# A change to a kernel

A Trainium2 kernel in Tile for eight cores. Each change is traced through the code before it is run; then its result is given, and at the end why.

## The inputs

From the reference program:

~~~python
kernel_name = 'mk_perceiver_d1_seqx_r4_1cd5a0'
~~~

The reference program's inputs, by name, type and shape, before any split over the cores:

~~~text
x: bfloat16 [4, 64, 256]
ctx_512: bfloat16 [4, 1024, 128]
L0_xattn_Wq: bfloat16 [256, 1024]
L0_xattn_Wk: bfloat16 [128, 1024]
L0_xattn_Wv: bfloat16 [128, 1024]
L0_xattn_Wo: bfloat16 [1024, 256]
L0_xattn_bo: bfloat16 [256]
L0_attn_k: bfloat16 [2048, 256]
L0_attn_v: bfloat16 [2048, 256]
L0_ffn_router_w: bfloat16 [8, 256]
L0_ffn_w1: bfloat16 [8, 256, 1024]
L0_ffn_b1: bfloat16 [8, 1024]
L0_ffn_w2: bfloat16 [8, 1024, 256]
L0_ffn_b2: bfloat16 [8, 256]
~~~

## The kernel

This version passes the check below.

~~~python
import math
from concourse import mybir
import concourse.bass as bass
from concourse.masks import make_identity
BF = mybir.dt.bfloat16
F32 = mybir.dt.float32
AF = mybir.ActivationFunctionType
ALU = mybir.AluOpType
AX = mybir.AxisListType
ET = mybir.EngineType
C8 = ("core_a", "core_b", "hbm")
GROUP = [list(range(8))]
DEN_MAX = 1e20
def input_shard_spec():
    return {
        "x": (("core_a", "core_b"), "hbm", None),
        "ctx_512": (("core_a", "core_b"), None, None),
        "L0_attn_k": (C8, None),
        "L0_attn_v": (C8, None),
        "L0_ffn_w1": (C8, None, None),
        "L0_ffn_b1": (C8, None),
        "L0_ffn_w2": (C8, None, None),
        "L0_ffn_b2": (C8, None),
    }
def kernel(tc, ins, outs):
    nc = tc.nc
    out = outs[0]
    with tc.sbuf_pool(name="sb", bufs=1) as sb, \
         tc.sbuf_pool(name="wk2", bufs=3) as wk, \
         tc.tile_pool(name="psM", bufs=3, space=bass.MemoryType.PSUM) as psM, \
         tc.tile_pool(name="psX", bufs=1, space=bass.MemoryType.PSUM) as psX, \
         tc.manual_schedule(engines={ET.PE, ET.DVE, ET.Activation, ET.Pool}):
        psS_cm = tc.tile_pool(name="psS", bufs=2, space=bass.MemoryType.PSUM)
        psS = psS_cm.__enter__()
        def pm(shape, dt=F32):
            return psM.tile(shape, dt, tag="m", name="m")
        def gather(dst, src, **kw):
            with tc.collective(replica_groups=GROUP, shared_outs=[dst], sems=1) as cc:
                (r,) = cc.sems
                inc = cc.remote_dma_broadcast_einops(dst, src, remote_sem=r, **kw)
                cc.wait_inc(r, inc, acquire=[dst])
        nc.scalar.preload_act_table_set("natural_log_exp_and_others")
        x_sb = sb.tile([32, 256], BF, name="x_sb")
        nc.sync.dma_start(out=x_sb[:], in_=ins["x"][0])
        ksh = sb.tile([128, 2, 256], BF, name="ksh")
        nc.sync.dma_start(out=ksh[:], in_=ins["L0_attn_k"][:, :].rearrange("(p a) c -> p a c", p=128))
        wqv = ins["L0_xattn_Wq"][:, :].rearrange("(a p) c -> p a c", p=128)
        wq = sb.tile([128, 2, 1024], BF, name="wq")
        nc.sync.dma_start(out=wq[:, :, 0:512], in_=wqv[:, :, 0:512])
        wks = sb.tile([128, 1024], BF, name="wks")
        nc.sync.dma_start(out=wks[:, 0:512], in_=ins["L0_xattn_Wk"][:, 0:512])
        ctx = sb.tile([128, 8, 128], BF, name="ctx")
        ctxv = ins["ctx_512"][0].rearrange("(p a) c -> p a c", p=128)
        for h in range(2):
            nc.sync.dma_start(out=ctx[:, 4 * h:4 * h + 4], in_=ctxv[:, 4 * h:4 * h + 4])
        nc.sync.dma_start(out=wks[:, 512:1024], in_=ins["L0_xattn_Wk"][:, 512:1024])
        nc.sync.dma_start(out=wq[:, :, 512:1024], in_=wqv[:, :, 512:1024])
        vsh = sb.tile([128, 2, 256], BF, name="vsh")
        nc.sync.dma_start(out=vsh[:], in_=ins["L0_attn_v"][:, :].rearrange("(p a) c -> p a c", p=128))
        wv = sb.tile([128, 1024], BF, name="wv")
        nc.sync.dma_start(out=wv[:], in_=ins["L0_xattn_Wv"][:, :])
        wo = sb.tile([128, 8, 256], BF, name="wo")
        nc.sync.dma_start(out=wo[:], in_=ins["L0_xattn_Wo"][:, :].rearrange("(a p) c -> p a c", p=128))
        wr = sb.tile([8, 256], BF, name="wr")
        nc.sync.dma_start(out=wr[:], in_=ins["L0_ffn_router_w"][:, :])
        w1 = sb.tile([128, 2, 1024], BF, name="w1")
        onesb = sb.tile([128, 512], BF, name="onesb")
        nc.vector.memset(onesb[:], 1.0)
        eps = sb.tile([128, 1], F32, name="eps")
        nc.vector.memset(eps[:], 1e-5)
        idb = sb.tile([128, 128], BF, name="idb")
        make_identity(nc, idb[:])
        hello = sb.tile([1, 8], BF, name="hello")
        nc.vector.memset(hello[:], 0.0)
        hello_all = sb.tile([1, 8, 8], BF, name="hello_all")
        gs = sb.tile([128, 64], BF, name="gs")
        kT = sb.tile([128, 8, 2, 2, 128], BF, name="kT")
        kTv = kT[:].rearrange("p r c a n -> p r (c a n)")
        G = sb.tile([128, 2, 256], BF, name="G")
        Gv = G[:].rearrange("p a (s f) -> p (a s) f", f=64)
        gp = sb.tile([128, 2, 256], BF, name="gp")
        gpv = gp[:].rearrange("p a (s f) -> p (a s) f", f=64)
        cc_cm = tc.collective(replica_groups=GROUP, shared_outs=[hello_all[:]], sems=1)
        cc = cc_cm.__enter__()
        (rh,) = cc.sems
        inc_h = cc.remote_dma_broadcast_einops(hello_all[:], hello[:], remote_sem=rh, repeat="R p f -> S p R f")
        b1 = sb.tile([128, 1024], BF, name="b1")
        nc.gpsimd.memset(b1[:], 0.0)
        nc.sync.dma_start(out=b1[0:1], in_=ins["L0_ffn_b1"][:, :])
        idf = sb.tile([128, 128], F32, name="idf")
        xpad = sb.tile([128, 256], BF, name="xpad")
        nc.gpsimd.memset(xpad[:], 0.0)
        nc.sync.dma_start(out=xpad[32:33], in_=ins["L0_xattn_bo"][:].unsqueeze(0))
        selx = sb.tile([128, 32], BF, name="selx")
        b2 = sb.tile([128, 256], BF, name="b2")
        qbd = sb.tile([128, 8, 2, 32], BF, name="qbd")
        nc.vector.memset(qbd[:], 0.0)
        meanb = sb.tile([128, 128], BF, name="meanb")
        nc.vector.memset(meanb[:], 1.0 / 256)
        nmeanb = sb.tile([128, 128], BF, name="nmeanb")
        nc.vector.memset(nmeanb[:], -1.0 / 256)
        mhalf = sb.tile([32, 1], F32, name="mhalf")
        nc.vector.memset(mhalf[:], -0.5)
        ctx1 = sb.tile([128, 8, 130], BF, name="ctx1")
        nc.vector.memset(ctx1[:, :, 128:130], 1.0)
        nc.vector.tensor_copy(selx[:], idb[:, 0:32])
        nc.vector.memset(selx[32:33], 1.0)
        dr = sb.tile([128, 2, 32], BF, name="dr")
        nc.vector.memset(dr[:], 0.0)
        ln8 = sb.tile([128, 1], F32, name="ln8")
        nc.vector.memset(ln8[:], -math.log(8.0))
        nc.vector.memset(b2[:], 0.0)
        nc.sync.dma_start(out=b2[0:1], in_=ins["L0_ffn_b2"][:, :])
        junk = [psX.tile([128, 512], F32, tag="x", name="junk")]
        def warm(n, cols=128):
            for _ in range(n):
                nc.tensor.matmul(junk[0][:, 0:cols], lhsT=onesb[:, 0:128], rhs=onesb[:, 0:cols], start=True, stop=True)
        warm(18)
        st = sb.tile([32, 6], F32, name="st")
        nc.vector.bn_stats(st[:], x_sb[:])
        mv = sb.tile([32, 2], F32, name="mv")
        nc.vector.bn_aggr(mv[:], st[:])
        nc.vector.tensor_scalar(dr[0:32, 0], idb[0:32, 0:32], mv[:, 1:2], None, op0=ALU.mult)
        xn = sb.tile([32, 256], BF, name="xn")
        nc.vector.tensor_scalar(xn[:], x_sb[:], mv[:, 0:1], None, op0=ALU.subtract)
        nc.vector.scalar_tensor_tensor(dr[0:32, 1], idb[0:32, 0:32], mv[:, 1:2], dr[0:32, 0], op0=ALU.mult, op1=ALU.subtract)
        lv1 = sb.tile([128, 32], F32, name="lv1")
        rb1 = sb.tile([128, 32], F32, name="rb1")
        kmean = sb.tile([128, 2], F32, name="kmean")
        kc = sb.tile([128, 2, 256], BF, name="kc")
        nc.scalar.activation(kc[:, 0], ksh[:, 0], AF.Copy, scale=-1.0 / 256, accum_out=kmean[:, 0:1])
        ksum = sb.tile([128, 1], F32, name="ksum")
        nc.vector.tensor_reduce(ksum[:], ksh[:, 1], axis=AX.X, op=ALU.add)
        wkT = sb.tile([128, 8, 128], BF, name="wkT")
        qp = sb.tile([128, 512], BF, name="qp")
        xnT = sb.tile([128, 2, 32], BF, name="xnT")
        ctxT = sb.tile([128, 8, 128], BF, name="ctxT")
        def wk_transpose(p0, p1, copy):
            wk_ps = pm([128, p1 - p0, 128], BF)
            for p in range(p0, p1):
                nc.tensor.transpose(wk_ps[:, p - p0, :], wks[:, p * 128:(p + 1) * 128], idb[:])
            copy(wkT[:, p0:p1], wk_ps[:])
        def q_heads(p0, p1, step=4):
            q_ps = pm([128, p1 - p0, 32])
            for p in range(p0, p1):
                for a in range(2):
                    nc.tensor.matmul(q_ps[:, p - p0, :], lhsT=wq[:, a, p * 128:(p + 1) * 128], rhs=xnT[:, a, :], start=(a == 0), stop=(a == 1))
            for u0 in range(0, p1 - p0, step):
                us = slice(u0, u0 + step)
                ds = slice(p0 + u0, p0 + u0 + step)
                for a in range(2):
                    hs = slice(64 * a, 64 * a + 64)
                    nc.vector.tensor_tensor(qbd[hs, ds, a, :], q_ps[hs, us], rb1[hs].unsqueeze(1).to_broadcast([64, step, 32]), op=ALU.mult)
        def q_fold(p0, p1, step=4):
            qp_ps = pm([128, p1 - p0, 64])
            for p in range(p0, p1):
                nc.tensor.matmul(qp_ps[:, p - p0, :], lhsT=wkT[:, p, :], rhs=qbd[:, p].rearrange("k a t -> k (a t)"),
                                 start=True, stop=True)
            for u in range(p0, p1, step):
                nc.vector.tensor_copy(qp[:, u * 64:(u + step) * 64], qp_ps[:, u - p0:u - p0 + step].rearrange("k p t -> k (p t)"))
        def ctx_transpose(a0, a1, ct_ps, copy):
            for a in range(a0, a1):
                nc.tensor.transpose(ct_ps[:, a - a0, :], ctx[:, a, :], idb[:])
            copy(ctxT[:, a0:a1], ct_ps[:])
        xnT_ps = pm([128, 2, 32], BF)
        for a in range(2):
            nc.tensor.transpose(xnT_ps[:, a, :], xn[:, a * 128:(a + 1) * 128], idb[0:32, 0:32])
        nc.vector.tensor_copy(xnT[:], xnT_ps[:])
        rb1_ps = pm([128, 32])
        for i in range(2):
            nc.tensor.matmul(rb1_ps[:], lhsT=onesb[:, 0:128], rhs=dr[:, i], start=(i == 0), stop=(i == 1))
        nc.scalar.activation(lv1[:], rb1_ps[:], AF.Ln, bias=eps[:], scale=1.0)
        nc.scalar.activation(rb1[:], lv1[:], AF.Exp, bias=ln8[:], scale=-0.5)
        warm(4)
        nc.gpsimd.tensor_scalar(kmean[:, 1:2], ksum[:], -1.0 / 256, None, op0=ALU.mult)
        nc.gpsimd.tensor_scalar(kc[:, 0], ksh[:, 0], kmean[:, 0:1], None, op0=ALU.add)
        nc.scalar.activation(kc[:, 1], ksh[:, 1], AF.Identity, bias=kmean[:, 1:2], scale=1.0)
        nc.gpsimd.tensor_copy(ctx1[:, :, 0:128], ctx[:])
        nc.gpsimd.tensor_copy(xpad[0:32], x_sb[:])
        q_heads(0, 4)
        wk_transpose(0, 2, nc.scalar.copy)
        wk_transpose(2, 4, nc.vector.tensor_copy)
        ctx_transpose(0, 4, psS.tile([128, 4, 128], BF, tag="s", name="ct"), nc.scalar.copy)
        q_fold(0, 4)
        ctx_transpose(4, 6, psS.tile([128, 2, 128], BF, tag="s", name="ct"), nc.scalar.copy)
        ctx_transpose(6, 8, pm([128, 2, 128], BF), nc.vector.tensor_copy)
        g_ps = psX.tile([128, 2, 256], F32, tag="x", name="g")
        for c in range(2):
            for a in range(2):
                nc.tensor.matmul(g_ps[:, c, :], lhsT=kc[:, a, c * 128:(c + 1) * 128], rhs=kc[:, a, :],
                                 start=(c == 0 and a == 0), stop=(c == 1 and a == 1))
        nc.scalar.copy(gp[:], g_ps[:])
        junk[0] = psX.tile([128, 512], F32, tag="x", name="junk")
        kTs = sb.tile([128, 2, 2, 128], BF, name="kTs")
        vsum = sb.tile([128, 2], F32, name="vsum")
        vmean = sb.tile([128, 2], F32, name="vmean")
        vpk = sb.tile([128, 514], BF, name="vpk")
        PTs = [None] * 4
        OT01 = sb.tile([128, 2, 128], BF, name="OT01")
        aT01 = sb.tile([128, 4, 32], BF, name="aT01")
        OT = [OT01[:, i, :] for i in range(2)] + [sb.tile([128, 128], BF, name="OT%d" % i)[:] for i in (2, 3)]
        aT = [aT01[:, 2 * i:2 * i + 2, :] for i in range(2)] + [sb.tile([128, 2, 32], BF, name="aT%d" % i)[:] for i in (2, 3)]
        os = [None] * 4
        rden = sb.tile([128, 4], F32, name="rden")
        def scores(i, cuts=(0, 8), between=None):
            s_ps = psS.tile([128, 8, 128], F32, tag="s", name="s")
            PT = sb.tile([128, 8, 128], BF, name="PT%d" % i)
            for a in range(8):
                if a == 5 and between is not None:
                    between()
                nc.tensor.matmul(s_ps[:, a, :], lhsT=ctxT[:, a, :], rhs=qp[:, i * 128:(i + 1) * 128], start=True, stop=True)
            for lo, hi in zip(cuts, cuts[1:]):
                nc.scalar.activation(PT[:, lo:hi].rearrange("k a m -> k (a m)"), s_ps[:, lo:hi].rearrange("k a m -> k (a m)"), AF.Exp)
            PTs[i] = PT
        def values(i, o_ps=None, a0=0, a1=8):
            PT = PTs[i]
            if o_ps is None:
                o_ps = pm([128, 129])
            for a in range(a0, a1):
                nc.tensor.matmul(o_ps[:], lhsT=PT[:, a, :], rhs=ctx1[:, a, 0:129], start=(a == 0), stop=(a == 7))
            return o_ps
        def normalize(i, o_ps, check=True, part=None):
            if part != 1:
                nc.vector.reciprocal(rden[:, i:i + 1], o_ps[:, 128:129])
                if check:
                    with nc.allow_low_precision("for the check of their range"):
                        nc.vector.tensor_copy(dchk[:, i:i + 1], o_ps[:, 128:129])
            if part != 0:
                o = wk.tile([128, 128], BF, name="o")
                nc.vector.tensor_scalar(o[:], o_ps[:, 0:128], rden[:, i:i + 1], None, op0=ALU.mult)
                os[i] = o
        def heads_T(i, copy=nc.vector.tensor_copy):
            oT_ps = pm([128, 128], BF)
            nc.tensor.transpose(oT_ps[:], os[i][:], idb[:])
            copy(OT[i], oT_ps[:])
        def heads(i, scale=None, copy=nc.vector.tensor_copy):
            a_ps = pm([128, 2, 64])
            for p in range(2 * i, 2 * i + 2):
                nc.tensor.matmul(a_ps[:, p - 2 * i, :], lhsT=wv[:, p * 128:(p + 1) * 128], rhs=OT[i][:, (p - 2 * i) * 64:(p - 2 * i) * 64 + 64],
                                 start=True, stop=True)
            for a in range(2):
                ks, cs = slice(64 * a, 64 * a + 64), slice(32 * a, 32 * a + 32)
                if scale is None:
                    copy(aT[i][ks], a_ps[ks, :, cs])
                else:
                    nc.vector.tensor_tensor(aT[i][ks], a_ps[ks, :, cs],
                                            scale[ks].rearrange("k (p n) -> k p n", p=2)[:, :, cs], op=ALU.mult)
        def heads_T01(copy):
            oT_ps = pm([128, 2, 128], BF)
            for i in range(2):
                nc.tensor.transpose(oT_ps[:, i, :], os[i][:], idb[:])
            copy(OT01[:], oT_ps[:])
        def heads01(copy):
            a_ps = pm([128, 4, 64])
            for p in range(4):
                nc.tensor.matmul(a_ps[:, p, :], lhsT=wv[:, p * 128:(p + 1) * 128], rhs=OT01[:, p // 2, (p % 2) * 64:(p % 2) * 64 + 64],
                                 start=True, stop=True)
            for a in range(2):
                ks, cs = slice(64 * a, 64 * a + 64), slice(32 * a, 32 * a + 32)
                copy(aT01[ks], a_ps[ks, :, cs])
        dchk = sb.tile([128, 8], BF, name="dchk")
        flag = sb.tile([1, 1], F32, name="flag")
        def proj_out(x1_ps, p0, p1, stop=False):
            for p in range(p0, p1):
                for c in range(2):
                    nc.tensor.matmul(x1_ps[:, c, :], lhsT=wo[:, p, c * 128:(c + 1) * 128], rhs=aT[p // 2][:, p % 2, :],
                                     start=False, stop=(stop and p == p1 - 1 and c == 1))
        def skip_in(x1_ps, start):
            for c in range(2):
                nc.tensor.matmul(x1_ps[:, c, :], lhsT=xpad[:, c * 128:(c + 1) * 128], rhs=selx[:], start=(start and c == 0), stop=False)
        scores(0)
        nc.vector.tensor_reduce(vsum[:, 0:1], vsh[:, 0], axis=AX.X, op=ALU.add)
        wk_transpose(4, 6, nc.vector.tensor_copy)
        q_heads(4, 6, 2)
        scores(1)
        wk_transpose(6, 8, nc.vector.tensor_copy)
        q_fold(4, 6, 2)
        q_heads(6, 8, 2)
        kt_ps = pm([128, 2, 2, 128], BF)
        for c in range(2):
            for a in range(2):
                nc.tensor.transpose(kt_ps[:, c, a, :], kc[:, a, c * 128:(c + 1) * 128], idb[:])
        nc.vector.tensor_copy(kTs[:], kt_ps[:])
        scores(2, between=lambda: q_fold(6, 8, 2))
        nc.vector.tensor_reduce(vsum[:, 1:2], vsh[:, 1], axis=AX.X, op=ALU.add)
        nc.vector.tensor_scalar(vmean[:], vsum[:], 1.0 / 256, None, op0=ALU.mult)
        o0_ps = values(0, None, 0, 5)
        scores(3, (0, 4, 8))
        values(0, o0_ps, 5, 8)
        normalize(0, o0_ps)
        w2 = sb.tile([128, 8, 256], BF, name="w2")
        vall = sb.tile([128, 8, 514], BF, name="vall")
        pad0 = sb.tile([1, 2], F32, name="pad0")
        nc.gpsimd.tensor_copy(idf[:], idb[:])
        cc.wait_inc(rh, inc_h, acquire=[hello_all[:]])
        cc_cm.__exit__(None, None, None)
        with tc.collective(replica_groups=GROUP, shared_outs=[gs[:], kTv, Gv, vall[:]], shared_ins=[gpv], sems=4) as cc:
            rg, rk, ra, rv = cc.sems
            inc_g = cc.remote_dma_broadcast_einops(gs[:], gpv, remote_sem=rg, reduce="R p S f -> S p f", op=ALU.add)
            inc_k = cc.remote_dma_broadcast_einops(kTv, kTs[:].rearrange("p c a n -> p (c a n)"), remote_sem=rk, repeat="R p f -> S p R f")
            for a in range(2):
                nc.gpsimd.tensor_scalar(vpk[:, a * 256:(a + 1) * 256], vsh[:, a, :], vmean[:, a:a + 1], None, op0=ALU.subtract)
            nc.gpsimd.tensor_copy(vpk[:, 512:514], vmean[:])
            cc.wait_inc(rg, inc_g, acquire=[gs[:]], acquire_for_writing=[gpv])
            inc_a = cc.remote_dma_broadcast_einops(Gv, gs[:], remote_sem=ra, repeat="R p f -> S p R f")
            inc_v = cc.remote_dma_broadcast_einops(vall[:], vpk[:], remote_sem=rv, repeat="R p f -> S p R f")
            for late in (w1[0:1, 0, 0:2], w2[0:1, 0, 0:2]):
                nc.gpsimd.memset(late, 0.0)
            nc.sync.dma_start(out=w1[:], in_=ins["L0_ffn_w1"][0].rearrange("(a p) c -> p a c", p=128))
            nc.sync.dma_start(out=w2[:], in_=ins["L0_ffn_w2"][0].rearrange("(a p) c -> p a c", p=128))
            same = sb.tile([128, 128], BF, name="same")
            nc.gpsimd.memset(same[:], 0.0)
            for b in range(4):
                nc.gpsimd.memset(same[32 * b:32 * b + 32, 32 * b:32 * b + 32], 1.0)
            wcol_i = sb.tile([128, 64], mybir.dt.int32, name="wcol_i")
            nc.gpsimd.iota(wcol_i[:].rearrange("q (a r p) -> q a r p", a=2, r=2), [[16, 2], [32, 2], [1, 16]], base=0, channel_multiplier=0)
            wcol = sb.tile([128, 64], F32, name="wcol")
            nc.gpsimd.tensor_copy(wcol[:], wcol_i[:])
            cc.wait_inc(rk, inc_k, acquire=[kTv])
            cc.wait_inc(ra, inc_a, acquire=[Gv])
            nc.gpsimd.memset(pad0[:], 0.0)
            cc.wait_inc(rv, inc_v, acquire=[vall[:]])
        normalize(1, values(1))
        o2_ps = values(2)
        xd_ps = psS.tile([128, 2, 512], F32, tag="s", name="xd")
        den_ps = xd_ps[:, 1, 0:1]
        x1_ps = xd_ps[:, 0, 0:64].rearrange("c (a t) -> c a t", a=2)
        oT3_ps = psS.tile([128, 128], F32, tag="s", name="od")
        oT_ps = oT3_ps[:]
        def den3(a0, a1):
            for a in range(a0, a1):
                nc.tensor.matmul(den_ps, lhsT=PTs[3][:, a, :], rhs=onesb[:, 0:1], start=(a == 0), stop=(a == 7))
        def values3(a0, a1):
            for a in range(a0, a1):
                nc.tensor.matmul(oT_ps, lhsT=ctx[:, a, :], rhs=PTs[3][:, a, :], start=(a == 0), stop=(a == 7))
        values3(0, 4)
        normalize(2, o2_ps)
        den3(0, 8)
        heads_T01(nc.scalar.copy)
        with nc.allow_low_precision("a factor of values that are bf16 too"):
            nc.vector.reciprocal(dchk[:, 7:8], den_ps)
            nc.vector.tensor_copy(dchk[:, 3:4], den_ps)
            nc.vector.tensor_copy(dchk[:, 4:7], rden[:, 0:3])
        values3(4, 8)
        nc.scalar.copy(OT[3], oT_ps)
        rdb_ps = pm([128, 128])
        nc.tensor.matmul(rdb_ps[:], lhsT=dchk[:, 7:8].to_broadcast([128, 128]), rhs=idb[:], start=True, stop=True)
        rdb = sb.tile([128, 128], F32, name="rdb")
        nc.scalar.copy(rdb[:], rdb_ps[:])
        fl_ps = psX.tile([128, 8], F32, tag="x", name="fl")
        nc.tensor.matmul(fl_ps[:], lhsT=onesb[:, 0:128], rhs=dchk[:], start=True, stop=True)
        heads_T(2)
        flg = sb.tile([1, 8], F32, name="flg")
        nc.vector.tensor_scalar(flg[:], fl_ps[0:1], DEN_MAX, 0.0, op0=ALU.is_gt, op1=ALU.add, accum_out=flag[:])
        junk[0] = psX.tile([128, 512], F32, tag="x", name="junk")
        heads01(nc.scalar.copy)
        rv = nc.values_load(flag[0:1, 0:1].bitcast(mybir.dt.int32), engines=(ET.PE, ET.Activation, ET.DVE), min_val=0, max_val=0x41000000,
                            skip_runtime_bounds_check_because="it counts 8 columns, as a float")
        skip_in(x1_ps, True)
        heads(3, rdb)
        heads(2, copy=nc.scalar.copy)
        proj_out(x1_ps, 0, 4)
        proj_out(x1_ps, 6, 8)
        proj_out(x1_ps, 4, 6, stop=True)
        x1b = sb.tile([128, 2, 32], BF, name="x1b")
        x1T = sb.tile([128, 2, 32], F32, name="x1T")
        nc.vector.tensor_copy(x1b[:], x1_ps)
        with tc.If(rv > 0, preferred_fallthrough_block=False):
            for i in range(4):
                s_ps = [pm([128, 512]) for _ in range(2)]
                mx = wk.tile([128, 2], F32, name="mx")
                for j in range(2):
                    nc.tensor.matmul(s_ps[j][:], lhsT=qp[:, i * 128:(i + 1) * 128],
                                     rhs=ctxT[:, 4 * j:4 * j + 4, :].rearrange("c a m -> c (a m)"), start=True, stop=True)
                    nc.vector.tensor_reduce(mx[:, j:j + 1], s_ps[j][:], axis=AX.X, op=ALU.max)
                nmx = wk.tile([128, 1], F32, name="nmx")
                nc.vector.tensor_reduce(nmx[:], mx[:], axis=AX.X, op=ALU.max, negate=True)
                P = wk.tile([128, 8, 128], BF, name="P")
                for j in range(2):
                    nc.scalar.activation(P[:, 4 * j:4 * j + 4].rearrange("k a m -> k (a m)"), s_ps[j][:], AF.Exp, bias=nmx[:], scale=1.0)
                for j in range(2):
                    PT_ps = pm([128, 4, 128], BF)
                    for a in range(4):
                        nc.tensor.transpose(PT_ps[:, a, :], P[:, 4 * j + a, :], idb[:])
                    nc.vector.tensor_copy(PTs[i][:, 4 * j:4 * j + 4], PT_ps[:])
                normalize(i, values(i), False)
                heads_T(i)
                heads(i)
            skip_in(x1_ps, True)
            proj_out(x1_ps, 0, 8, stop=True)
            nc.vector.tensor_copy(x1b[:], x1_ps)
        nc.scalar.copy(x1T[:], x1_ps)
        nc.scalar.preload_act_table(AF.Gelu)
        psS_cm.__exit__(None, None, None)
        psH_cm = tc.tile_pool(name="psH", bufs=4, space=bass.MemoryType.PSUM)
        psH = psH_cm.__enter__()
        x1l = sb.tile([128, 2, 32], BF, name="x1l")
        prod = sb.tile([128, 2, 32], BF, name="prod")
        n2 = sb.tile([32, 1], F32, name="n2")
        rn = sb.tile([32, 1], BF, name="rn")
        scn = sb.tile([128, 16, 32], F32, name="scn")
        scs = sb.tile([128, 16, 32], F32, name="scs")
        g2 = sb.tile([128, 16, 32], BF, name="g2")
        def stage2(x2_ps):
            gx_ps = pm([128, 2, 32])
            for c in range(2):
                for a in range(2):
                    nc.tensor.matmul(gx_ps[:, c, :], lhsT=G[:, a, c * 128:(c + 1) * 128], rhs=x1b[:, a, :],
                                     start=(a == 0), stop=(a == 1))
            warm(1, 256)
            nc.vector.tensor_tensor(prod[:], gx_ps[:], x1b[:], op=ALU.mult)
            sc_ps = [psH.tile([128, 8, 32], F32, tag="h", name="sc") for _ in range(2)]
            def bank_scores(j0, j1):
                for j in range(j0, j1):
                    for a in range(2):
                        nc.tensor.matmul(sc_ps[j // 8][:, j % 8, :], lhsT=kT[:, j // 2, a, j % 2, :], rhs=x1b[:, a, :],
                                         start=(a == 0), stop=(a == 1))
            bank_scores(0, 8)
            n2_ps = pm([32, 1])
            for a in range(2):
                nc.tensor.matmul(n2_ps[:], lhsT=prod[:, a, :], rhs=onesb[:, 0:1], start=(a == 0), stop=(a == 1))
            nc.vector.tensor_scalar(n2[:], n2_ps[:], 1.0 / 2048, None, op0=ALU.mult)
            nc.gpsimd.tensor_tensor(rn[:], n2[:], mhalf[:], op=ALU.pow)
            nc.scalar.copy(scs[:, 0:8], sc_ps[0][:])
            bank_scores(8, 16)
            nc.scalar.copy(scs[:, 8:16], sc_ps[1][:])
            nc.vector.tensor_tensor(x1l[:], x1T[:], x1b[:], op=ALU.subtract)
            for c in range(2):
                for part in (x1b, x1l):
                    nc.tensor.matmul(x2_ps[:, c, :], lhsT=idb[:], rhs=part[:, c, :], start=(c == 0 and part is x1b), stop=False)
                    for a in range(2):
                        nc.tensor.matmul(x2_ps[:, c, :], lhsT=nmeanb[:], rhs=part[:, a, :], start=False, stop=False)
            rb_ps = pm([128, 32])
            nc.tensor.matmul(rb_ps[:], lhsT=rn[:].to_broadcast([32, 128]), rhs=idb[0:32, 0:32], start=True, stop=True)
            for h in range(4):
                hs = slice(4 * h, 4 * h + 4)
                nc.vector.tensor_tensor(scn[:, hs], scs[:, hs], rb_ps[:].unsqueeze(1).to_broadcast([128, 4, 32]), op=ALU.mult)
                nc.scalar.activation(g2[:, hs], scn[:, hs], AF.Gelu)
            wrT_ps = pm([128, 2, 8], BF)
            for a in range(2):
                nc.tensor.transpose(wrT_ps[:, a, :], wr[:, a * 128:(a + 1) * 128], idb[0:8, 0:8])
            nc.vector.tensor_copy(wrT[:], wrT_ps[:])
            for q in range(2):
                ffn1_bias(q)
            nc.scalar.preload_act_table_set("natural_log_exp_and_others")
            for h in range(2):
                for j in range(8 * h, 8 * h + 8):
                    for c in range(2):
                        nc.tensor.matmul(x2_ps[:, c, :], lhsT=vall[:, j // 2, (j % 2) * 256 + c * 128:(j % 2) * 256 + (c + 1) * 128], rhs=g2[:, j, :],
                                         start=False, stop=(j == 15 and c == 1))
        hT = sb.tile([128, 8, 256], BF, name="hT")
        h_ps = [None] * 4
        def ffn1_bias(q):
            h_ps[q] = psH.tile([128, 2, 256], F32, tag="h", name="h")
            for jj in range(2):
                j = 2 * q + jj
                nc.tensor.matmul(h_ps[q][:, jj, :], lhsT=b1[:, j * 128:(j + 1) * 128], rhs=onesb[:, 0:256],
                                 start=(jj == 0), stop=False)
        wrT = sb.tile([128, 2, 8], F32, name="wrT")
        x2_ps = pm([128, 2, 32])
        stage2(x2_ps)
        sel = sb.tile([128, 2, 32], BF, name="sel")
        nc.gpsimd.memset(sel[:], 0.0)
        E32 = sb.tile([128, 32], F32, name="E32")
        uw = sb.tile([128, 2, 32], F32, name="uw")
        u = sb.tile([128, 2], F32, name="u")
        Lm = sb.tile([128, 2, 64], F32, name="Lm")
        with nc.allow_low_precision("sums of zeros and a one"):
            nc.vector.tensor_reduce(sel[:, 0, 0:16], idb[:].rearrange("q (r p) -> q p r", p=16), axis=AX.X, op=ALU.add)
        nc.vector.tensor_copy(sel[:, 1, 16:32], sel[:, 0, 0:16])
        nc.vector.tensor_reduce(E32[:], idb[:].rearrange("q (g n) -> q n g", n=32), axis=AX.X, op=ALU.add)
        nc.vector.tensor_tensor(uw[:], wcol[:].rearrange("q (a n) -> q a n", a=2), E32[:].unsqueeze(1).to_broadcast([128, 2, 32]), op=ALU.mult)
        nc.vector.tensor_reduce(u[:], uw[:], axis=AX.X, op=ALU.add)
        x2c = sb.tile([128, 2, 32], F32, name="x2c")
        nc.vector.tensor_copy(x2c[:], x2_ps[:])
        m2_ps = pm([128, 32])
        for part in (x1b, x1l):
            for a in range(2):
                nc.tensor.matmul(m2_ps[:], lhsT=meanb[:], rhs=part[:, a, :], start=(part is x1b and a == 0), stop=False)
        for j in range(16):
            nc.tensor.matmul(m2_ps[:], lhsT=vall[:, j // 2, 512 + j % 2:513 + j % 2].to_broadcast([128, 128]), rhs=g2[:, j, :], start=False, stop=(j == 15))
        sq = sb.tile([128, 2, 32], BF, name="sq")
        nc.vector.tensor_tensor(sq[:], x2c[:], x2c[:], op=ALU.mult)
        l_ps = pm([32, 8])
        for a in range(2):
            nc.tensor.matmul(l_ps[:], lhsT=x2c[:, a, :], rhs=wrT[:, a, :], start=(a == 0), stop=(a == 1))
        lm = sb.tile([32, 1], F32, name="lm")
        x2T = sb.tile([128, 2, 32], F32, name="x2T")
        nc.vector.tensor_tensor(x2T[:], x2c[:], m2_ps[:].unsqueeze(1).to_broadcast([128, 2, 32]), op=ALU.add)
        nc.vector.tensor_reduce(lm[:], l_ps[:], axis=AX.X, op=ALU.max, negate=True)
        ls = sb.tile([32, 8], F32, name="ls")
        nc.vector.tensor_scalar(ls[:], l_ps[:], lm[:], None, op0=ALU.add)
        v_ps = pm([128, 32])
        for a in range(2):
            nc.tensor.matmul(v_ps[:], lhsT=meanb[:], rhs=sq[:, a, :], start=(a == 0), stop=(a == 1))
        vc_ps = pm([32, 1])
        for a in range(2):
            nc.tensor.matmul(vc_ps[:], lhsT=sq[:, a, :], rhs=meanb[:, 0:1], start=(a == 0), stop=(a == 1))
        lv3 = sb.tile([128, 32], F32, name="lv3")
        rb3 = sb.tile([128, 32], F32, name="rb3")
        lv3c = sb.tile([32, 1], F32, name="lv3c")
        rb3c = sb.tile([32, 1], F32, name="rb3c")
        nc.scalar.activation(lv3[:], v_ps[:], AF.Ln, bias=eps[:], scale=1.0)
        nc.scalar.activation(lv3c[:], vc_ps[:], AF.Ln, bias=eps[0:32], scale=1.0)
        nc.scalar.activation(rb3[:], lv3[:], AF.Exp, scale=-0.5)
        nc.scalar.activation(rb3c[:], lv3c[:], AF.Exp, scale=-0.5)
        xn3 = sb.tile([128, 64], BF, name="xn3")
        warm(1, 384)
        nc.vector.tensor_tensor(xn3[:].rearrange("c (a t) -> c a t", a=2), x2c[:], rb3[:].unsqueeze(1).to_broadcast([128, 2, 32]), op=ALU.mult)
        xg = sb.tile([128, 8, 64], BF, name="xg")
        ptok = sb.tile([128, 2], F32, name="ptok")
        r3 = rb3c[:]
        ex = sb.tile([32, 8], F32, name="ex")
        es = sb.tile([32, 1], F32, name="es")
        nc.scalar.activation(ex[:], ls[:], AF.Exp, scale=r3, accum_out=es[:])
        nc.scalar.preload_act_table(AF.Gelu)
        nc.vector.reciprocal(es[:], es[:])
        pr = sb.tile([32, 8], F32, name="pr")
        nc.vector.tensor_scalar(pr[:], ex[:], es[:], None, op0=ALU.mult)
        for a in range(2):
            nc.vector.tensor_scalar(Lm[:, a, :], wcol[:], u[:, a:a + 1], None, op0=ALU.is_lt)
        pad = sb.tile([1, 2], F32, name="pad")
        with tc.collective(replica_groups=GROUP, shared_outs=[xg[:], ptok[:]], sems=2) as cc:
            rx, rp = cc.sems
            inc_x = cc.remote_dma_broadcast_einops(xg[:], xn3[:], remote_sem=rx, repeat="R p f -> S p R f")
            inc_p = 0
            for a in range(2):
                inc_p += cc.remote_dma_broadcast_einops(ptok[:, a:a + 1], pr[16 * a:16 * a + 16, :].unsqueeze(2), remote_sem=rp,
                                                        rearrange="R p S f -> S (R p) f")
            cc.wait_inc(rx, inc_x, acquire=[xg[:]])
            nc.gpsimd.memset(pad[:], 0.0)
            cc.wait_inc(rp, inc_p, acquire=[ptok[:]])
        for q in range(2, 4):
            ffn1_bias(q)
        ycol = [slice(0, 256), slice(0, 128), slice(128, 256)]
        y_ps = [pm([128, n]) for n in (256, 128, 128)]
        for y in range(3):
            nc.tensor.matmul(y_ps[y][:], lhsT=onesb[:, 0:128], rhs=b2[:, ycol[y]], start=True, stop=False)
        xgv = xg[:].rearrange("c r (h a p) -> c h a r p", h=2, a=2)
        def ffn1(q):
            for jj in range(2):
                j = 2 * q + jj
                for h in range(2):
                    for a in range(2):
                        nc.tensor.matmul(h_ps[q][:, jj, a * 128:(a + 1) * 128], lhsT=w1[:, h, j * 128:(j + 1) * 128],
                                         rhs=xgv[:, h, a], start=False, stop=(h == 1 and a == 1 and jj == 1))
            nc.scalar.activation(hT[:, 2 * q:2 * q + 2, :], h_ps[q][:], AF.Gelu)
        ffn1(0)
        ffn1(1)
        def ffn2(y):
            a = min(y, 1)
            for j in range(8):
                nc.tensor.matmul(y_ps[y][:], lhsT=hT[:, j, a * 128:(a + 1) * 128], rhs=w2[:, j, ycol[y]], start=False, stop=(j == 7))
        pt3 = sb.tile([128, 3, 2], BF, name="pt3")
        pr1 = sb.tile([128, 2], F32, name="pr1")
        nc.vector.tensor_copy(pt3[:, 0], ptok[:])
        nc.vector.tensor_tensor(pr1[:], ptok[:], pt3[:, 0], op=ALU.subtract)
        nc.vector.tensor_copy(pt3[:, 1], pr1[:])
        nc.vector.tensor_tensor(pt3[:, 2], pr1[:], pt3[:, 1], op=ALU.subtract)
        rhsE = sb.tile([128, 6, 32], BF, name="rhsE")
        nc.vector.tensor_tensor(rhsE[:], E32[:].unsqueeze(1).to_broadcast([128, 6, 32]),
                                pt3[:].rearrange("q i a -> q (i a)").unsqueeze(2).to_broadcast([128, 6, 32]), op=ALU.mult)
        ffn1(2)
        ffn1(3)
        pb_ps = psH.tile([128, 64], F32, tag="h", name="pb")
        for i in range(3):
            nc.tensor.matmul(pb_ps[:], lhsT=same[:], rhs=rhsE[:, 2 * i:2 * i + 2].rearrange("q a n -> q (a n)"), start=(i == 0), stop=(i == 2))
        cmp = sb.tile([128, 64], F32, name="cmp")
        eqm = sb.tile([128, 64], F32, name="eqm")
        rk = sb.tile([128, 2], F32, name="rk")
        re = sb.tile([128, 2], F32, name="re")
        for a in range(2):
            nc.vector.tensor_scalar(cmp[:], pb_ps[:], ptok[:, a:a + 1], 0.0, op0=ALU.is_gt, op1=ALU.add, accum_out=rk[:, a:a + 1])
            nc.vector.scalar_tensor_tensor(eqm[:], pb_ps[:], ptok[:, a:a + 1], Lm[:, a, :], op0=ALU.is_equal, op1=ALU.mult,
                                           accum_out=re[:, a:a + 1])
        nc.vector.tensor_tensor(rk[:], rk[:], re[:], op=ALU.add)
        gt = sb.tile([128, 2], F32, name="gt")
        nc.vector.scalar_tensor_tensor(gt[:], rk[:], 16.5, ptok[:], op0=ALU.is_lt, op1=ALU.mult)
        for y in range(3):
            ffn2(y)
        yg = [sb.tile([128, 256], BF, name="yg%d" % a) for a in range(2)]
        yr = sb.tile([128, 2, 256], BF, name="yr")
        nc.vector.tensor_scalar(yg[0][:], y_ps[0][:], gt[:, 0:1], None, op0=ALU.mult)
        nc.scalar.activation(yg[1][:, 0:128], y_ps[1][:], AF.Copy, scale=gt[:, 1:2])
        nc.vector.tensor_scalar(yg[1][:, 128:256], y_ps[2][:], gt[:, 1:2], None, op0=ALU.mult)
        with tc.collective(replica_groups=GROUP, shared_outs=[yr[:]], sems=1) as cc:
            (r,) = cc.sems
            inc = 0
            for a in range(2):
                inc += cc.remote_dma_broadcast_einops(yr[:, a, :], yg[a][:], remote_sem=r, rearrange="R (S p) f -> S (R p) f")
            cc.wait_inc(r, inc, acquire=[yr[:]])
        f_ps = [psH.tile([32, 128], F32, tag="h", name="f") for _ in range(2)]
        for c in range(2):
            nc.tensor.matmul(f_ps[c][:], lhsT=x2T[:, c, :], rhs=idf[:], start=True, stop=False)
        warm(10)
        for c in range(2):
            for a in range(2):
                nc.tensor.matmul(f_ps[c][:], lhsT=sel[:, a, :], rhs=yr[:, a, c * 128:(c + 1) * 128], start=False, stop=(a == 1))
        fo = [sb.tile([32, 128], BF, name="fo%d" % c) for c in range(2)]
        nc.vector.tensor_copy(fo[0][:], f_ps[0][:])
        nc.scalar.copy(fo[1][:], f_ps[1][:])
        fall = sb.tile([32, 8, 256], BF, name="fall")
        with tc.collective(replica_groups=GROUP, shared_outs=[fall[:]], sems=1) as cc:
            (r,) = cc.sems
            inc = 0
            for c in range(2):
                inc += cc.remote_dma_broadcast_einops(fall[:, :, c * 128:(c + 1) * 128], fo[c][:], remote_sem=r, repeat="R p f -> S p R f")
            cc.wait_inc(r, inc, acquire=[fall[:]])
        nc.sync.dma_start(out=out[:, :, :].flatten().rearrange("(r t c) -> t r c", r=8, t=32), in_=fall[:])
        psH_cm.__exit__(None, None, None)
~~~

## The check

Each version is built for the chip and then run in the instruction-level simulator with its race detector on. The run must end, and the outputs must be finite and agree with the reference within bounds. A version can fail by a data race, a semaphore race, a deadlock, NaN or inf, wrong values, a read of memory that it has not written, or a refusal by the build. The simulator fills memory that was never written with NaN and refuses most reads of bytes that still belong to an earlier tile. Tile gives a tile its slot at its first write; tiles of one tag take their slots in the order in which the code first writes them, while other ready work may be reordered; a deadlock over slots is found when the kernel is built.

## Change 1, to the kernel above

~~~diff
--- before.py
+++ after.py
@@ -99,6 +99,8 @@
         nc.vector.memset(meanb[:], 1.0 / 256)
         nmeanb = sb.tile([128, 128], BF, name="nmeanb")
         nc.vector.memset(nmeanb[:], -1.0 / 256)
+        r2048 = sb.tile([128, 1], BF, name="r2048")
+        nc.vector.memset(r2048[:], 1.0 / 2048)
         mhalf = sb.tile([32, 1], F32, name="mhalf")
         nc.vector.memset(mhalf[:], -0.5)
         ctx1 = sb.tile([128, 8, 130], BF, name="ctx1")
@@ -115,7 +117,8 @@
         def warm(n, cols=128):
             for _ in range(n):
                 nc.tensor.matmul(junk[0][:, 0:cols], lhsT=onesb[:, 0:128], rhs=onesb[:, 0:cols], start=True, stop=True)
-        warm(18)
+        warm(2)
+        warm(4, 512)
         st = sb.tile([32, 6], F32, name="st")
         nc.vector.bn_stats(st[:], x_sb[:])
         mv = sb.tile([32, 2], F32, name="mv")
@@ -171,7 +174,7 @@
             nc.tensor.matmul(rb1_ps[:], lhsT=onesb[:, 0:128], rhs=dr[:, i], start=(i == 0), stop=(i == 1))
         nc.scalar.activation(lv1[:], rb1_ps[:], AF.Ln, bias=eps[:], scale=1.0)
         nc.scalar.activation(rb1[:], lv1[:], AF.Exp, bias=ln8[:], scale=-0.5)
-        warm(4)
+        warm(1, 512)
         nc.gpsimd.tensor_scalar(kmean[:, 1:2], ksum[:], -1.0 / 256, None, op0=ALU.mult)
         nc.gpsimd.tensor_scalar(kc[:, 0], ksh[:, 0], kmean[:, 0:1], None, op0=ALU.add)
         nc.scalar.activation(kc[:, 1], ksh[:, 1], AF.Identity, bias=kmean[:, 1:2], scale=1.0)
@@ -354,14 +357,16 @@
         nc.vector.tensor_scalar(flg[:], fl_ps[0:1], DEN_MAX, 0.0, op0=ALU.is_gt, op1=ALU.add, accum_out=flag[:])
         junk[0] = psX.tile([128, 512], F32, tag="x", name="junk")
         heads01(nc.scalar.copy)
-        rv = nc.values_load(flag[0:1, 0:1].bitcast(mybir.dt.int32), engines=(ET.PE, ET.Activation, ET.DVE), min_val=0, max_val=0x41000000,
-                            skip_runtime_bounds_check_because="it counts 8 columns, as a float")
         skip_in(x1_ps, True)
         heads(3, rdb)
         heads(2, copy=nc.scalar.copy)
         proj_out(x1_ps, 0, 4)
+        rv = nc.values_load(flag[0:1, 0:1].bitcast(mybir.dt.int32), engines=(ET.PE, ET.Activation, ET.DVE), min_val=0, max_val=0x41000000,
+                            skip_runtime_bounds_check_because="it counts 8 columns, as a float")
         proj_out(x1_ps, 6, 8)
         proj_out(x1_ps, 4, 6, stop=True)
+        for late in (G[:, 0, 0:128], kT[:, 0, 0, 0, :]):
+            nc.tensor.matmul(junk[0][:, 0:1], lhsT=late, rhs=onesb[:, 0:1], start=True, stop=True)
         x1b = sb.tile([128, 2, 32], BF, name="x1b")
         x1T = sb.tile([128, 2, 32], F32, name="x1T")
         nc.vector.tensor_copy(x1b[:], x1_ps)
@@ -418,8 +423,8 @@
             bank_scores(0, 8)
             n2_ps = pm([32, 1])
             for a in range(2):
-                nc.tensor.matmul(n2_ps[:], lhsT=prod[:, a, :], rhs=onesb[:, 0:1], start=(a == 0), stop=(a == 1))
-            nc.vector.tensor_scalar(n2[:], n2_ps[:], 1.0 / 2048, None, op0=ALU.mult)
+                nc.tensor.matmul(n2_ps[:], lhsT=prod[:, a, :], rhs=r2048[:], start=(a == 0), stop=(a == 1))
+            nc.vector.tensor_copy(n2[:], n2_ps[:])
             nc.gpsimd.tensor_tensor(rn[:], n2[:], mhalf[:], op=ALU.pow)
             nc.scalar.copy(scs[:, 0:8], sc_ps[0][:])
             bank_scores(8, 16)
~~~

### Trace

1. The diff, hunk by hunk.
 a. New SBUF tile `r2048` [128,1] bf16 in pool `sb`, filled by a DVE memset of 1/2048.
 b. `warm(18)` becomes `warm(2)` plus `warm(4, 512)`: PE writes to the first `junk` tile, psX tag "x".
 c. `warm(4)` becomes `warm(1, 512)`: same tile.
 d. `values_load` of `flag` moves from after `heads01` to between `proj_out(x1_ps, 0, 4)` and `proj_out(x1_ps, 6, 8)`, on PE, Activation and DVE.
 e. Two new matmuls read `G[:, 0, 0:128]` and `kT[:, 0, 0, 0, :]` and write column 0 of the third `junk`.
 f. The n2 matmuls take `rhs=r2048[:]`, and the scaling `tensor_scalar` becomes `tensor_copy(n2[:], n2_ps[:])`.

2. `r2048`: 1/2048 is 2^-11, a power of two, so bf16 holds it exactly. The tile takes one 2-byte element per partition before padding, and `sb` gains one small allocation. The memset covers all of [128,1], stands on DVE between the memsets of `nmeanb` and `mhalf`, and is the sole writer. The first reader is in `stage2`, far later. A PE read of a DVE-written tile gets a tracked dependency. Nothing is unwritten.

3. The warm matmuls. Does 512 columns fit? `junk` is [128,512] F32: 512 × 4 = 2048 bytes, exactly the 2 KiB bank that the Trainium skill gives as the limit of one matmul output. `onesb` is [128,512], so `onesb[:, 0:512]` is in bounds, and its memset fills all columns. `warm(2)` writes columns 0..127 twice, and `warm(4, 512)` writes 0..511 four times, all with start and stop. Each is a group alone, and PE keeps its matmuls in program order. No engine reads `junk`, so its values do not matter.

4. `warm(1, 512)` comes after `rb1_ps` and before `g_ps`. It still writes the first `junk`, which holds the only psX slot until `g_ps` is first written. `g_ps` is written by PE later in program order, so the slot passes on within PE. The order of tag "x" is unchanged up to there. There is no slot cycle.

5. The moved load: does anything between the old and new places use `rv`? Between them stand `skip_in(x1_ps, True)`, `heads(3, rdb)`, `heads(2, copy=nc.scalar.copy)` and `proj_out(x1_ps, 0, 4)`. None names `rv`. The earlier `rv`, a semaphore from `rg, rk, ra, rv = cc.sems`, has its last use in `cc.wait_inc(rv, inc_v, ...)` inside the collective, before both places. The first use of the loaded value is `tc.If(rv > 0, ...)`, after the new place. Names are sound.

6. Could the load's wait make a cycle? The writer of `flag` is the DVE `tensor_scalar` on `fl_ps` with `accum_out=flag[:]`. It waits on the fl matmul, which waits on `dchk`, written by DVE earlier still. `dchk` columns 0..2 come from `normalize`, 3 and 7 from `den_ps`, 4..6 from `rden`. All of that precedes `heads01` in program order. On PE, the queue is now fl, heads_T(2), heads01, skip_in, heads 3, heads 2, proj_out 0..3, load. On DVE, flg precedes the multiplies of `heads(3, rdb)` and the load. On ACT the load comes after the `heads(2)` copies, which need only PE matmuls issued before PE's load. Each wait points backward, so it closes.

7. The load now sits in the middle of the accumulation in `x1_ps`. It issues no PSUM write, so has_written bits stay. The group still starts with `skip_in` c=0 (start), then c=1 overwrites on clear bits, and `proj_out` adds pairs 0..3, 6..7, 4..5. All eight pairs are covered, with stop at p=5, c=1. The fallback in the `If` is intact.

8. The late matmuls, shapes: `G` is [128,2,256], so lhsT is [128,128] bf16. `kT` is [128,8,2,2,128], so the slice is [128,128] bf16. rhs `onesb[:, 0:1]` is [128,1]. The output is [128,1] F32 in PSUM. K is 128 on both sides. These are legal PE operands, with one moving column as `den3` also has.

9. Late matmuls, data: who wrote the bytes? `Gv` and `kTv` are views of `G` and `kT`, and remote writes from all eight cores fill them. `kTv` is [128,8,512], with every rank's block in place by `cc.wait_inc(rk, inc_k, acquire=[kTv])`. `Gv` is complete by `cc.wait_inc(ra, inc_a, acquire=[Gv])`. Both stand in the code before `normalize(1, values(1))`, so the new reads follow the acquire and depend on it. `G[:, 0, 0:128]` is half of one row set, inside the acquired range. No unwritten or racing read results.

10. Does an earlier PE wait for the gathers hang? Pool's waits rk and ra need sends by every core. Those need `kTs` (DVE copy of `kt_ps`, before `scores(2)`), `gp` (ACT copy of `g_ps`), `vpk` (Pool itself, from `vmean`) and `gs`. `idf` needs `idb` only. None depends on PE work after the late matmuls or on the `If`. Every core's Pool can send without its PE passing this point. PE stalls there for a finite time.

11. The third `junk`: its first write moves from `warm(1, 256)` in `stage2` to the late matmul. Is the slot free? The previous written tenant is `fl_ps`, whose last reader is the DVE `flg` instruction. The second `junk` is never written, since no `warm` stands between `g_ps` and `fl_ps`. So the order of first writes is junk, g, fl, junk. The late matmul waits for `flg`, already met by PE's own load of `flag`. PE and DVE therefore never meet in that bank. No other tag "x" tile follows, and the `If` body uses only tag "m" and `x1_ps`.

12. The late matmuls' bank is psX's one bank. psM takes 3, psS takes 2 × 2 = 4, psX 1: eight in all. `x1_ps` lies in an "s" slot, so the start flag on `junk` clears no bits of it. The x1b copy on DVE waits on the `proj_out` writes to its own bank while PE writes `junk` elsewhere.

13. The n2 change. Matmul: lhsT `prod[:, a, :]` [128,32], rhs [128,1], out [32,1], both bf16, with start at a=0 and stop at a=1. Each product is scaled by an exact power of two, so the fp32 sum is that of the former code times 2^-11, barring underflow. `tensor_copy` reads PSUM F32 and writes SBUF F32 [32,1], which VectorE may do. Pool's `pow` then reads `n2` from SBUF, not PSUM. No second scaling remains, and none is missing.

14. Weighing. No changed place opens a race, a cycle, an unwritten read or a value change. The riskiest new access is the early PE read of `G` and `kT`, closed by `cc.wait_inc(ra, inc_a, acquire=[Gv])` and the matching rk wait. Residual doubt is over how the builder treats a register load between accumulating matmuls, which the printed lines give no reason to fear. The forecast is a pass.

Verdict before the run: it passes the check (chance of passing: 93 in 100).

### Result

The version passed the check.

## Why change 1 passed

A near version was refused by the build:

~~~text
ValueError: I-761 (InstTensorTensor): ins[0], tensor 'm_758', is in PSUM, which the Pool engine (nc.gpsimd) cannot read or write, and the compiler refuses it. Issue this instruction on nc.vector or nc.scalar, or give it a tensor in SBUF
~~~

From that version to this one:

~~~diff
--- before.py
+++ after.py
@@ -402,4 +402,5 @@
         x1l = sb.tile([128, 2, 32], BF, name="x1l")
         prod = sb.tile([128, 2, 32], BF, name="prod")
+        n2 = sb.tile([32, 1], F32, name="n2")
         rn = sb.tile([32, 1], BF, name="rn")
         scn = sb.tile([128, 16, 32], F32, name="scn")
@@ -424,5 +425,6 @@
             for a in range(2):
                 nc.tensor.matmul(n2_ps[:], lhsT=prod[:, a, :], rhs=r2048[:], start=(a == 0), stop=(a == 1))
-            nc.gpsimd.tensor_tensor(rn[:], n2_ps[:], mhalf[:], op=ALU.pow)
+            nc.vector.tensor_copy(n2[:], n2_ps[:])
+            nc.gpsimd.tensor_tensor(rn[:], n2[:], mhalf[:], op=ALU.pow)
             nc.scalar.copy(scs[:, 0:8], sc_ps[0][:])
             bank_scores(8, 16)
~~~

The place that could most easily have broken is the evacuation of `n2_ps`. Its scaling moves into the matmul through `rhs=r2048[:]`, exact in bf16 as 2^-11, so the old DVE `tensor_scalar` looks removable. `n2_ps` comes from `pm`, which is PSUM, and the `pow` runs on Pool. `nc.vector.tensor_copy(n2[:], n2_ps[:])` keeps it right: Pool reads `n2`, an SBUF tile.

The near version lacked that copy and passed `n2_ps[:]` as the first input of `nc.gpsimd.tensor_tensor(rn[:], ...)`. The build refused I-761 at `ins[0]`, tensor 'm_758'. The name `m` is what `pm` gives its tiles, so it is `n2_ps`. The rule stands in the message and in the Trainium skill's PSUM page: GpSimd cannot access PSUM.

The new early reads of `G` and `kT` are held by the acquires of `Gv` and `kTv`. `cc.wait_inc` holds no engine by itself; this core's later reads of those buffers wait for the announced counts. The third `junk` takes its slot after `flg` has read `fl_ps`. The moved load still precedes `tc.If(rv > 0, ...)`.

The trace in hindsight. The forecast was right. Step 13 decided it: `tensor_copy` evacuates PSUM and "Pool's `pow` then reads `n2` from SBUF, not PSUM", the line the near version lacked.

Step 10 is false in "Pool's waits rk and ra" as waits at those lines: `cc.wait_inc` by default executes nothing and holds no engine, so Pool does not wait at these two lines, while the late matmuls on PE, which read `kT` and `G`, wait for the counts. It is also false that those two "need sends" of `vpk`: `vpk` feeds only `inc_v` on semaphore rv. The absence of a hang still holds, since none of the sends that fill `kT`, `gs` and `G` depends on the late matmuls or on PE work after them.

Step 9's conclusion stands, because `acquire=` orders the later reads. The result settles step 14's doubt about a register load between accumulating matmuls, for the build and the simulator only; on a chip it is not run.

To carry over. When a scale is folded into a matmul and the PSUM evacuation then seems redundant, check which engine reads the result next: a Pool reader still needs a copy to SBUF by DVE or ScalarE.
